# A change to a kernel

A Trainium2 kernel in raw Bass. Each change is traced through the code before it is run; then its result is given, and at the end why.

## The inputs

From the reference program:

~~~python
kernel_name = 'mk_decoder_postln_d1_seqx_r8_675d49'
~~~

The reference program's inputs, by name, type and shape:

~~~text
x: float32 [4, 256, 256]
itok_BxS_13_99985: int32 [4, 256]
ctx_2048: float32 [4, 256, 256]
L0_attn_q_proj: float32 [256, 256]
L0_attn_k_proj: float32 [256, 256]
L0_attn_v_proj: float32 [256, 256]
L0_attn_o_proj: float32 [256, 256]
L0_ffn_Wr: float32 [256, 4]
L0_ffn_br: float32 [4]
L0_ffn_Wg: float32 [4, 256, 1024]
L0_ffn_Wu: float32 [4, 256, 1024]
L0_ffn_Wd: float32 [4, 1024, 256]
~~~

## The kernel

This version passes the check below. Parts that the changes do not touch are left out, as marked.

~~~python
from contextlib import ExitStack
import numpy as np
import concourse.bass as bass
import concourse.mybir as mybir
F32, F16, BF16, I32 = mybir.dt.float32, mybir.dt.float16, mybir.dt.bfloat16, mybir.dt.int32
ALU, ACT, AX = mybir.AluOpType, mybir.ActivationFunctionType, mybir.AxisListType
P = 128
B, S, D = 4, 256, 256
H, DK = 16, 16
E, F = 4, 1024
T = B * S
NT = T // P
TB = S // P
NK = D // P
NF = F // P
NS = NT + E - 1
G = 4
# ... lines 18 to 21 left out
SLOT = 64
ROW = D + 2
VOCAB_PART = 12500 // E
W_SCALE = 256.0
EPS = 1e-5
# ... lines 27 to 34 stand in the diff
NR3 = (E - 1) * T + NS * P
CH = 1024
NCTX = E * NK * D // CH
EW = 2 * NK * F + NF * D
NCH = NCTX + E * EW // CH
RING = 4
# ... lines 41 to 46 stand in the diff
    with ctx:
        def sb(name, shape, dt):
            return ctx.enter_context(nc.sbuf_tensor(name, shape, dt))
        def sem(name):
            return ctx.enter_context(nc.semaphore(name))
        wf_hi = sb("wf_hi", [P, E * EW], F16)
# ... lines 53 to 58 left out
        identF = sb("identF", [P, P], F32)
        identH = sb("identH", [P, P], F16)
        identB = sb("identB", [P, P], BF16)
        before = sb("before", [P, P], F16)
        ones = sb("ones", [P, P], F16)
        maskS = sb("maskS", [P, G, P], BF16)
# ... lines 65 to 81 stand in the diff
        base_e = sb("base_e", [P, E], F32)
        where = sb("where", [P, NS, E], F32)
        pos = sb("pos", [P, NS], F32)
        pos_i = sb("pos_i", [P, NS], I32)
        tile_ge = sb("tile_ge", [P, NS, E - 1], F32)
        tile_e = sb("tile_e", [P, NS], F32)
        tile_i = sb("tile_i", [P, 2, NS], I32)
        wr_sb = sb("wr_sb", [P, NK, E], F32)
        br_sb = sb("br_sb", [P, E], F32)
        lg = sb("lg", [P, NS, E], F32)
        ex = sb("ex", [P, NS, E], F32)
        ohf = sb("ohf", [P, NS, E], F32)
        top = sb("top", [P, NS], F32)
        valid = sb("valid", [P, NS], F32)
        off = sb("off", [P, NS], F32)
# ... lines 97 to 107 left out
        def carve(shape, dt):
            n = int(np.prod(shape))
            size = n * (4 if dt in (F32, I32) else 2)
            a = arena[:, at[0] // 4:(at[0] + size) // 4]
            at[0] += size
            assert at[0] <= ARENA, at[0]
            if dt != F32:
                a = a.bitcast(dt)
            names = "abcd"[:len(shape)]
            return a.rearrange(f"p ({' '.join(names)}) -> p {' '.join(names)}", **dict(zip(names, shape)))
# ... lines 118 to 141 left out
        XS = carve([NS, ROW], F32)
        X2 = carve([NS, ROW], F32)
        a_hi = [carve([NK, P], F16) for _ in range(2)]
        a_lo = [carve([NK, P], F16) for _ in range(2)]
        sg = carve([F], F32)
        hh = carve([F], F32)
# ... lines 148 to 154 stand in the diff
        ps = ctx.enter_context(nc.psum_tensor("ps", [P, 8, 512], F32))
        def ps16(k, rows=slice(0, P)):
            return ps[rows, k, :].bitcast(F16)
        sorted2 = nc.dram_tensor("sorted2", [NS * P, ROW], F32, kind="Internal").ap()
        sorted3 = nc.dram_tensor("sorted3", [NR3, ROW], F32, kind="Internal").ap()
        in_ids, in_wo, in_xtok, in_r = (sem(n) for n in ("in_ids", "in_wo", "in_xtok", "in_r"))
        in_wqkv = [sem(f"in_wqkv{k}") for k in range(NK)]
        in_xT = [sem(f"in_xT{b}") for b in range(B)]
        in_ch = [sem(f"in_ch{r}") for r in range(RING)]
        in_late = [sem(f"in_late{r}") for r in range(LATE)]
        const_z, const_r, const_s, const_m, const_q2, fillrow = (sem(n) for n in (
            "const_z", "const_r", "const_s", "const_m", "const_q2", "fillrow"))
        filled = sem("filled")
        w_hi, w_lo, x_hi, x_lo, c_hi, c_lo = (sem(n) for n in ("w_hi", "w_lo", "x_hi", "x_lo", "c_hi", "c_lo"))
        proj_qk, proj_v, qkv_hi, qkv_lo = (sem(n) for n in ("proj_qk", "proj_v", "qkv_hi", "qkv_lo"))
        kT_rdy, qT_rdy, kT_done, q_even, q_odd = (sem(n) for n in ("kT_rdy", "qT_rdy", "kT_done", "q_even", "q_odd"))
        s_rdy, maxed, m_neg, mT_rdy, mT_done, m_row = (sem(n) for n in (
            "s_rdy", "maxed", "m_neg", "mT_rdy", "mT_done", "m_row"))
        st_rdy, exped, p_lo, av_rdy, o_read, o_norm = (sem(n) for n in (
            "st_rdy", "exped", "p_lo", "av_rdy", "o_read", "o_norm"))
# ... lines 175 to 194 stand in the diff
            return (1, 7, 4, 6)[tt] if tt < 2 * TB else 7
        bank_kT, bank_qT = bank_qk, bank_v
        def bank_mT(b):
# ... lines 198 to 207 left out
        def chunk_src(c):
            return ring[:, (c % RING) * CH:(c % RING + 1) * CH]
        xT_st = ring[:, 0:NK * T].rearrange("p (k t) -> p k t", k=NK)
        wqkv_st = ring[:, NK * T:NK * (T + 3 * D)].rearrange("p (k n) -> p k n", k=NK)
        wo_st = ring[:, NK * (T + 3 * D):NK * (T + 4 * D)].rearrange("p (k n) -> p k n", k=NK)
        xTv_hi = xT_hi[:, :].rearrange("p (k t) -> p k t", k=NK)
# ... lines 214 to 221 stand in the diff
            r = n % RING
            return ring[:, r * CH:(r + 1) * CH], in_ch[r], 16 * (n // RING + 1)
        block = ctx.enter_context(nc.Block())
        @block.sync
        def _(sp):
            sp.dma_start(ids_sb[:, :], ids).then_inc(in_ids, 16)
            sp.dma_start(xT_st[:, :, 0:S], xT[:, :, 0:S]).then_inc(in_xT[0], 16)
            for k in range(NK):
                sp.dma_start(wqkv_st[:, k], wqkvT[:, k]).then_inc(in_wqkv[k], 16)
            for b in range(1, B):
                sp.dma_start(xT_st[:, :, b * S:(b + 1) * S], xT[:, :, b * S:(b + 1) * S]).then_inc(in_xT[b], 16)
            sp.dma_start(wo_st, woT).then_inc(in_wo, 16)
# ... lines 234 to 240 left out
            def load(n):
# ... lines 242 to 253 left out
                dst, arrived, _ = staged(n)
                sp.dma_start(dst, src).then_inc(arrived, 16)
            def max_rows(b):
                sp.wait_ge(mT_done, b + 1)
                for par in range(2):
                    row = par * SLOT + 3 * DK
# ... lines 260 to 273 left out
            sp.wait_ge(scat2, 16 * NT)
            for i in range(NS):
                sp.dma_start(XS[:, i, :], sorted2[i * P:(i + 1) * P, :]).then_inc(ld2[i], 16)
            while n < NCH:
                load(n)
                n += 1
            sp.wait_ge(row_rdy, 1)
            for i in range(NS):
# ... lines 282 to 288 stand in the diff
            links = [0]
            def link(ins):
                links[0] += 1
                ins.then_inc(link_g, 1)
                pool.wait_ge(link_g, links[0])
            g.iota(tiles[:, :], pattern=[[1, NS]], base=0, channel_multiplier=0,
# ... lines 295 to 301 stand in the diff
            g.memset(reset_e[:, :, :], 1.0)
            g.memset(ones[:, :].bitcast(F32), float(np.array([0x3C003C00], np.uint32).view(np.float32)[0]))
            g.memset(identH[:, :].bitcast(F32), 0.0)
# ... lines 305 to 310 stand in the diff
                g.memset(Qs[j][:, :, 3, :], 0.0)
                g.memset(Ks[j][:, :, 3, :], 0.0)
            link(g.affine_select(out=identH[:, :], in_=identH[:, :], compare_op=ALU.not_equal, fill=1.0,
                                 base=0, pattern=[[-1, P]], channel_multiplier=1))
# ... lines 315 to 320 left out
            g.affine_select(out=identB[:, :], in_=identB[:, :], compare_op=ALU.not_equal, fill=1.0,
                            base=0, pattern=[[-1, P]], channel_multiplier=1)
            g.affine_select(out=maskS[:, :, :], in_=maskS[:, :, :], compare_op=ALU.is_ge, fill=NEG,
                            base=0, pattern=[[0, G], [-1, P]], channel_multiplier=1).then_inc(const_m, 1)
            g.memset(identF[:, :], 0.0)
            link(g.memset(maskT[:, :, :].bitcast(F32), 0.0))
            g.affine_select(out=identF[:, :], in_=identF[:, :], compare_op=ALU.not_equal, fill=1.0,
                            base=0, pattern=[[-1, P]], channel_multiplier=1)
            g.affine_select(out=maskT[:, :, :], in_=maskT[:, :, :], compare_op=ALU.is_ge, fill=NEG,
                            base=0, pattern=[[0, G], [1, P]], channel_multiplier=-1).then_inc(const_m, 1)
# ... lines 331 to 343 left out
            def scatter2(b):
                for j in range(TB):
                    tt = TB * b + j
                    pool.wait_ge(x1_rdy, tt + 1)
                    g.indirect_dma_start(sorted2[:, :], bass.IndirectOffsetOnAxis(ap=pos_i[:, tt:tt + 1], axis=0),
                                         X1[:, tt, :], None, bounds_check=NS * P - 1,
                                         oob_is_err=False).then_inc(scat2, 16)
            for n in range(STEPS):
# ... lines 352 to 359 left out
                g.tensor_tensor(Pl[n % 2][:, c], Pf[:, c], Ph[n % 2][:, c], ALU.subtract).then_inc(p_lo, 1)
                if n >= 3 * NG + 1 and n - 3 * NG - 1 < B - 2:
                    if n == 3 * NG + 1:
                        pool.wait_ge(filled, 32)
                        pool.wait_ge(pos_rdy, 1)
                    scatter2(n - 3 * NG - 1)
            pool.wait_ge(mv1, NT - TB)
            inv_std(mv[:, :, 1], TB, rs1)
            scatter2(B - 2)
            pool.wait_ge(mv1, NT)
# ... lines 370 to 386 stand in the diff
                pool.wait_ge(ve3, i + 1)
                g.tensor_tensor(rstd[:, p:p + 1], veps[:, p:p + 1], minus_half[:, 0:1], ALU.pow).then_inc(rs3, 1)
                pool.wait_ge(f3, i + 1)
                g.indirect_dma_start(out, bass.IndirectOffsetOnAxis(ap=out_i[:, p:p + 1], axis=0),
                                     fin[p], None, bounds_check=T - 1,
                                     oob_is_err=False).then_inc(scat_out[p], 16)
# ... lines 393 to 397 left out
        def _(act):
# ... lines 399 to 483 left out
            def exps_router(part):
                first, last = PARTS[part]
# ... lines 486 to 490 left out
            for s in range(NS + 6):
# ... lines 492 to 501 left out
                if 0 <= i < NS:
# ... lines 503 to 505 left out
                    a.activation(sg[:, 0:D], ps[:, 2, 0:D], ACT.Silu, scale=1 / W_SCALE).then_inc(sg2, 1)
                i = s - 2
                if 0 <= i < NS:
# ... lines 509 to 511 left out
                    a.activation(h_hi[:, 0:NK], ps[:, 3, 0:D].rearrange("p (k t) -> p k t", k=NK),
                                 ACT.Copy).then_inc(h2hi, 1)
                i = s - 5
                if 0 <= i < NS:
                    act.wait_ge(x2T_rdy, i + 1)
                    if i >= 1:
# ... lines 518 to 531 stand in the diff
                    act.wait_ge(gu_b, i - 1)
                a.activation(a_hi[p], ps[:, 6, 0:D].rearrange("p (k t) -> p k t", k=NK), ACT.Copy).then_inc(a3hi, 1)
            def silu(i, half):
                act.wait_ge((gu_a, gu_b)[half], i + 1)
                if not (isinstance(i, int) and i < 1):
                    act.wait_ge(h3, 2 * i + half - 1)
                a.activation(sg[:, half * 512:(half + 1) * 512], ps[:, 2 * half, :], ACT.Silu,
                             scale=1 / W_SCALE).then_inc(sg3, 1)
            def h_hi3(i):
                act.wait_ge(h3T, i + 1)
                if not (isinstance(i, int) and i < 1):
                    act.wait_ge(y3, i)
# ... lines 544 to 551 stand in the diff
                if not last:
                    x_hi3(i + 1, 1 - p)
                silu(i, 1)
# ... lines 555 to 561 stand in the diff
            tile(NS - 1, (NS - 1) % 2, last=True)
            act.wait_ge(y3, NS - 1)
            for c in range(2):
                act.wait_ge(endT, c + 1)
                a.activation(h_hi[:, 4 * c:4 * c + 4], ps[:, 4 + c, :].rearrange("p (k t) -> p k t", t=P),
                             ACT.Copy).then_inc(end_hi, 1)
        @block.vector
        def _(dve):
            v = nc.vector
            links = [0]
            def link(ins):
                links[0] += 1
                ins.then_inc(link_v, 1)
                dve.wait_ge(link_v, links[0])
            def split_lo(n):
                dve.wait_ge(c_hi, n + 1)
# ... lines 578 to 585 stand in the diff
                link(v.tensor_tensor(tile_ge[:, :, :], tiles[:, :].unsqueeze(2).to_broadcast([P, NS, E - 1]),
                                     end_e[:, 0:E - 1].unsqueeze(1).to_broadcast([P, NS, E - 1]), ALU.is_ge))
                link(v.reduce_sum(tile_e[:, :], tile_ge[:, :, :], AX.X))
                v.tensor_copy(tile_i[:, which, :], tile_e[:, :]).then_inc(tile_rdy, 1)
            def running():
                link(v.tensor_tensor_scan(run[:, :, :].rearrange("p e i -> p (e i)"),
                                          reset[:, :, :].rearrange("p e i -> p (e i)"),
                                          cnt[:, :, :].rearrange("p e i -> p (e i)"), 0.0, ALU.mult, ALU.add))
            def counts():
                dve.wait_ge(cnt_rdy, 1)
                v.tensor_copy(cum[:, 0:NT, :], ps[:, 7, 0:NT * E].rearrange("p (i e) -> p i e", e=E))
                v.tensor_copy(cnt[:, :, 0:NT], ps[:, 7, 256:256 + NT * E].rearrange("p (i e) -> p e i", e=E)
                              ).then_inc(cnt_sb, 1)
            def slots():
                link(v.tensor_tensor(base_e[:, :], end_e[:, :], nt_e[:, :], ALU.subtract))
                link(v.tensor_tensor(run[:, :, 0:NT], run[:, :, 0:NT], cnt[:, :, 0:NT], ALU.subtract))
                link(v.scalar_tensor_tensor(out=run[:, :, 0:NT], in0=base_e[:, :].unsqueeze(2).to_broadcast([P, E, NT]),
                                            scalar=float(P), in1=run[:, :, 0:NT], op0=ALU.mult, op1=ALU.add))
                link(v.tensor_tensor(where[:, 0:NT, :], cum[:, 0:NT, :],
                                     run[:, :, 0:NT].rearrange("p e i -> p i e"), ALU.add))
# ... lines 606 to 658 stand in the diff
                                     jump[:, 0:E - 1].unsqueeze(1).to_broadcast([P, NS, E - 1]), ALU.mult))
                link(v.reduce_sum(tile_row[:, :], tile_ge[:, :, :], AX.X))
                v.tensor_tensor(row_i[:, :], tile_row[:, :], steps[:, :], ALU.add).then_inc(row_rdy, 1)
# ... lines 662 to 667 left out
            v.tensor_tensor(oh[:, 0:NT, :].rearrange("p i e -> p e i"), ge[:, 0:E, :], ge[:, 1:E + 1, :],
                            ALU.subtract).then_inc(oh_rdy, 1)
# ... lines 670 to 705 left out
            def maxima(b, g):
                n = NG * b + g
                dst = Mx[:, :, :, 2 * g:2 * g + 2].rearrange("p t r a -> p t a r")
# ... lines 709 to 730 left out
            def outputs(b, g):
# ... lines 732 to 742 left out
                dst = On[:, :, g * G * DK:(g + 1) * G * DK]
                for q in range(TB):
                    ins = v.tensor_tensor(dst[:, q].rearrange("p (a c) -> p a c", c=DK), Oa[:, q * G:(q + 1) * G, :],
# ... lines 746 to 800 left out
            for step in range(STEPS):
# ... lines 802 to 825 left out
                if 1 <= step < STEPS - 1 and n < ATT_CHUNKS:
                    split_lo(n)
                    n += 1
                if projected_at(step) is not None:
                    proj_lo(projected_at(step))
# ... lines 831 to 837 stand in the diff
            stats1(B - 2)
            norm1(B - 2)
            o_lo(B - 1)
            split_lo(n)
# ... lines 842 to 844 left out
            norm1(B - 1)
            while n < NCH - LAST:
                split_lo(n)
# ... lines 848 to 860 stand in the diff
                                    a_hi[s % 2], ALU.subtract).then_inc(a2lo, 1)
                j = s - 3
                if 0 <= j < NS:
# ... lines 864 to 866 left out
                    v.scalar_tensor_tensor(out=res[j % 2], in0=ps[:, (4, 7)[j % 2], 0:D], scalar=inv,
                                           in1=XS[:, j, 0:D], op0=ALU.mult, op1=ALU.add).then_inc(r2, 1)
# ... lines 869 to 879 left out
                if 0 <= i < NS:
                    dve.wait_ge(h2hi, i + 1)
                    v.tensor_tensor(h_lo[:, 0:NK], ps[:, 3, 0:D].rearrange("p (k t) -> p k t", k=NK),
                                    h_hi[:, 0:NK], ALU.subtract).then_inc(h2lo, 1)
                if 0 <= j < NS:
                    dve.wait_ge(bn2, j + 1)
                    v.bn_aggr(mv[:, j % 2, :], st[:, j % 2, :]).then_inc(mv2, 1)
                i = s - 4
                if 0 <= i < NS:
# ... lines 889 to 904 stand in the diff
                                a_hi[p], ALU.subtract).then_inc(a3lo, 1)
            def gated(i, half):
                dve.wait_ge(sg3, 2 * i + half + 1)
                if not (isinstance(i, int) and i < 1):
                    dve.wait_ge(h3T, i)
                v.scalar_tensor_tensor(out=hh[:, half * 512:(half + 1) * 512], in0=ps[:, 2 * half + 1, :], scalar=inv,
                                       in1=sg[:, half * 512:(half + 1) * 512],
                                       op0=ALU.mult, op1=ALU.mult).then_inc(h3, 1)
            def h_lo3(i):
                dve.wait_ge(h3hi, i + 1)
                v.tensor_tensor(h_lo, ps[:, 4:6, :].rearrange("p c (k t) -> p (c k) t", t=P), h_hi,
                                ALU.subtract).then_inc(h3lo, 1)
            def statistics(i, p, scattered):
                row = XS[:, bass.ds(i, 1), :].rearrange("p o d -> p (o d)")
                dve.wait_ge(y3, i + 1)
                if scattered is not None:
                    dve.wait_ge(scat_out[p], 16 * scattered)
                v.scalar_tensor_tensor(out=res[p], in0=ps[:, 7, 0:D], scalar=row[:, D + 1:D + 2],
                                       in1=row[:, 0:D], op0=ALU.mult, op1=ALU.add).then_inc(r3, 1)
                dve.wait_ge(r3, i + 1)
                v.bn_stats(st[:, p, :], res[p]).then_inc(bn3, 1)
                dve.wait_ge(bn3, i + 1)
                v.tensor_copy(out_i[:, p:p + 1], row[:, D:D + 1])
                v.bn_aggr(mv[:, p, :], st[:, p, :]).then_inc(mv3, 1)
            def finish(i, p):
                dve.wait_ge(rs3, i + 1)
# ... lines 931 to 950 stand in the diff
            tile(NS - 1, 0, last=True, scattered=(NS - 2) // 2)
            for c in range(2):
                dve.wait_ge(end_hi, c + 1)
                v.tensor_tensor(h_lo[:, 4 * c:4 * c + 4], ps[:, 4 + c, :].rearrange("p (k t) -> p k t", t=P),
                                h_hi[:, 4 * c:4 * c + 4], ALU.subtract).then_inc(end_lo, 1)
# ... lines 956 to 959 left out
        def _(pe):
            t = nc.tensor
            def count(bank, first, last):
                n = (last - first) * E
# ... lines 964 to 969 stand in the diff
                        last = t.matmul(dst, xs(k), ws(k), start=(k == 0 and m == 0), stop=(k == nk - 1 and m == 2))
                return last
            def keep_warm(n, moving, bank=6):
                for _ in range(n):
                    t.matmul(ps[:, bank, 0:moving.shape[-1]], ones[:, :], moving, start=True, stop=True)
            pe.wait_ge(const_r, 1)
            pe.wait_ge(oh_rdy, 1)
# ... lines 977 to 1060 left out
            def values(b, g):
# ... lines 1062 to 1070 left out
                for i in range(G):
                    h = G * g + i
                    for qt, parts in ((0, ((0, 0),)), (1, ((1, 0), (2, 1)))):
                        dst = ps[:, 6, (qt * G + i) * w:(qt * G + i + 1) * w]
# ... lines 1075 to 1156 left out
            experts = [pe.value_load(tile_i[0:1, 0, i:i + 1], min_val=0, max_val=E - 1) for i in range(NS)]
# ... lines 1158 to 1160 left out
            for s in range(NS + 7):
# ... lines 1162 to 1169 left out
                if 0 <= i < NS:
                    if i == 0:
                        pe.wait_ge(c_lo, CTX_AT + NCTX)
                    expert = experts[i]
# ... lines 1174 to 1188 left out
                if 0 <= i < NS:
                    expert = experts[i]
# ... lines 1191 to 1205 left out
                if 0 <= i < NS:
                    if i == 0:
                        pe.wait_ge(in_r, 32)
# ... lines 1209 to 1237 stand in the diff
                    at_ = lambda k, n=n: expert * EW + (n * NK + k) * F + half * 512
                    last = three(ps[:, 2 * half + n, :], lambda k: a_hi[p][:, k], lambda k: a_lo[p][:, k],
                                 lambda k: wf_hi[:, bass.ds(at_(k), 512)],
                                 lambda k: wf_lo[:, bass.ds(at_(k), 512)], NK)
# ... lines 1242 to 1248 stand in the diff
                                       identF[:, :])
# ... lines 1250 to 1290 stand in the diff
                last = t.transpose(ps[:, 4 + k // 4, (k % 4) * P:(k % 4 + 1) * P], hh[:, k * P:(k + 1) * P],
                                   identF[:, :])
                if k % 4 == 3:
                    last.then_inc(endT, 1)
            pe.wait_ge(a3lo, NS)
            keep_warm(WARM_END, wf_hi[:, 0:512])
            pe.wait_ge(mv3, NS - 1)
# ... lines 1298 to 1304 left out
def kernel(x, itok_BxS_13_99985, ctx_2048, L0_attn_q_proj, L0_attn_k_proj, L0_attn_v_proj, L0_attn_o_proj,
# ... lines 1306 to 1315 left out
    wf = [np.concatenate([chunked(np.asarray(w)[e]).reshape(P, -1) for w in (L0_ffn_Wg, L0_ffn_Wu, L0_ffn_Wd)],
                         axis=1) for e in range(E)]
# ... lines 1318 to 1336 left out
~~~

## The check

Each version is built for the chip and then run in the instruction-level simulator with its race detector on. The run must end, and the outputs must be finite and agree with the reference within bounds. A version can fail by a data race, a semaphore race, a deadlock, NaN or inf, wrong values, a read of memory that it has not written, or a refusal by the build. The simulator fills memory that was never written with NaN and refuses most reads of bytes that still belong to an earlier tile.

## Change 1, to the kernel above

~~~diff
--- before.py
+++ after.py
@@ -27,8 +27,9 @@
 NEG = -3.0e38
 PAD_TOKEN = 4096.0
 NOWHERE = 8192.0
-PARTS = ((0, 7), (7, NS))
-PART_BANK = (6, 1)
+PARTS = ((0, 4), (4, 8), (8, 10), (10, NS))
+PART_BANK = (6, 1, 6, 1)
+WIDE = max(b - a for a, b in PARTS) + 1
 PEEL = 4
 LOOPS = (NS - 1 - PEEL) // 2
 assert PEEL + 2 * LOOPS + 1 == NS
@@ -41,6 +42,8 @@
 LATE = 7
 LAST = 5
 WARM_START, WARM_GAP, WARM_END = 30, 8, 5
+WARM_SCATTER, WARM_LOAD = 10, 6
+SCATTER_LAG = PARTS[0][1] + 3
 DOWN = 2 * NK * F
 def build(nc, x_tok, xT, ids, wqkvT, woT, ctxT, Wr, br, Wf, out):
     ctx = ExitStack()
@@ -65,17 +68,18 @@
         maskT = sb("maskT", [P, G, P], BF16)
         fill = sb("fill", [P, ROW], F32)
         steps = sb("steps", [P, NS], F32)
-        region = sb("region", [P, E], F32)
         tiles = sb("tiles", [P, NS], F32)
-        reset = sb("reset", [P, E, NS], F32)
+        reset = sb("reset", [P, E, NT], F32)
         reset_e = sb("reset_e", [P, NS, E], F32)
-        cum = sb("cum", [P, NS, E], F32)
+        region_h = sb("region_h", [P, WIDE, E], F16)
+        oh_sum = sb("oh_sum", [P, len(PARTS), E], F16)
+        cum = sb("cum", [P, NT, E], F32)
         minus_half = sb("minus_half", [P, NS], F32)
         ids_sb = sb("ids_sb", [P, NT], I32)
         ge = sb("ge", [P, E + 1, NT], F32)
         oh = sb("oh", [P, NS, E], F16)
-        cnt = sb("cnt", [P, E, NS], F32)
-        run = sb("run", [P, E, NS], F32)
+        cnt = sb("cnt", [P, E, NT], F32)
+        run = sb("run", [P, E, NT], F32)
         over = sb("over", [P, E, NT], F32)
         nt_e = sb("nt_e", [P, E], F32)
         end_e = sb("end_e", [P, E], F32)
@@ -148,7 +152,6 @@
         h_hi = carve([NF, P], F16)
         h_lo = carve([NF, P], F16)
         x2T = carve([NK, P], F32)
-        xrow = carve([D], F32)
         res = [carve([D], F32) for _ in range(2)]
         fin = [carve([D], F32) for _ in range(2)]
         late = [carve([CH], F32) for _ in range(LATE)]
@@ -175,20 +178,21 @@
         oT_rdy, oT_hi, oT_lo, wo_rdy, res1, bn1, mv1, rs1, x1_rdy = (sem(n) for n in (
             "oT_rdy", "oT_hi", "oT_lo", "wo_rdy", "res1", "bn1", "mv1", "rs1", "x1_rdy"))
         link_v, link_g = sem("link_v"), sem("link_g")
-        oh_rdy, cnt_rdy, cnt_sb, pos_rdy, tile_rdy = (sem(n) for n in ("oh_rdy", "cnt_rdy", "cnt_sb", "pos_rdy", "tile_rdy"))
+        oh_rdy, sum_rdy, cnt_rdy, cnt_sb, pos_rdy, tile_rdy = (sem(n) for n in (
+            "oh_rdy", "sum_rdy", "cnt_rdy", "cnt_sb", "pos_rdy", "tile_rdy"))
         scat2, scat3 = sem("scat2"), sem("scat3")
         scat_out = [sem(f"scat_out{i}") for i in range(2)]
         ld2 = [sem(f"ld2_{i}") for i in range(NS)]
-        ld3 = [sem(f"ld3_{i}") for i in range(PEEL + 2)]
+        ld3 = [sem(f"ld3_{i}") for i in range(NS)]
         a2T, a2hi, a2lo, z_rdy, sg2, h2, h2T, h2hi, h2lo, y2, r2, bn2, mv2, rs2, x2_rdy, x2T_rdy, x2T_sb, lg_rdy = (
             sem(n) for n in ("a2T", "a2hi", "a2lo", "z_rdy", "sg2", "h2", "h2T", "h2hi", "h2lo", "y2", "r2", "bn2", "mv2",
                              "rs2", "x2_rdy", "x2T_rdy", "x2T_sb", "lg_rdy"))
-        lg_sb, ex_rdy, w_rdy, row_rdy = (sem(n) for n in ("lg_sb", "ex_rdy", "w_rdy", "row_rdy"))
+        lg_sb, ex_rdy, w_rdy, row_rdy, valid_rdy = (sem(n) for n in ("lg_sb", "ex_rdy", "w_rdy", "row_rdy", "valid_rdy"))
         p_lo_last = sem("p_lo_last")
         endT, end_hi, end_lo = sem("endT"), sem("end_hi"), sem("end_lo")
-        a3T, a3hi, a3lo, gu_a, gu_b, sg3, h3, h3T, h3hi, h3lo, y3, r3, bn3, mv3, ve3, xrow_rdy, rs3, f3 = (
+        a3T, a3hi, a3lo, gu_a, gu_b, sg3, h3, h3T, h3hi, h3lo, y3, r3, bn3, mv3, ve3, rs3, f3 = (
             sem(n) for n in ("a3T", "a3hi", "a3lo", "gu_a", "gu_b", "sg3", "h3", "h3T", "h3hi", "h3lo", "y3",
-                             "r3", "bn3", "mv3", "ve3", "xrow_rdy", "rs3", "f3"))
+                             "r3", "bn3", "mv3", "ve3", "rs3", "f3"))
         def bank_qk(tt):
             return (0, 2, 3, 5)[tt] if tt < 2 * TB else 0
         def bank_v(tt):
@@ -214,8 +218,14 @@
         xTv_lo = xT_lo[:, :].rearrange("p (k t) -> p k t", k=NK)
         ATT_CHUNKS = NCH - LATE - RING
         CTX_AT = 8
-        ORDER = list(range(NCTX, NCH))
-        ORDER = ORDER[:CTX_AT] + list(range(NCTX)) + ORDER[CTX_AT:]
+        per = EW // CH
+        gate_up_of = [[NCTX + e * per + c for c in range(DOWN // CH)] for e in range(E)]
+        down_of = [[NCTX + e * per + c for c in range(DOWN // CH, per)] for e in range(E)]
+        ORDER = (gate_up_of[0] + gate_up_of[1] + list(range(NCTX)) + gate_up_of[2] + down_of[0] + gate_up_of[3] +
+                 down_of[1] + down_of[2] + down_of[3])
+        assert ORDER.index(NCTX - 1) == CTX_AT + NCTX - 1
+        assert min(ORDER.index(c) for c in gate_up_of[3] + down_of[3]) >= ATT_CHUNKS
+        assert all(ORDER.index(c) < NCH - LAST for e in range(E) for c in gate_up_of[e])
         def staged(n):
             if n >= NCH - LATE:
                 return late[n - (NCH - LATE)], in_late[n - (NCH - LATE)], 16
@@ -282,7 +292,7 @@
                 row = sp.value_load(row_i[0:1, i:i + 1], min_val=0, max_val=NR3 - P)
                 if i == 0:
                     sp.wait_ge(scat3, 16 * NS)
-                sp.dma_start(XS[:, i, :], sorted3[bass.ds(row, P), :]).then_inc(ld3[min(i, PEEL + 1)], 16)
+                sp.dma_start(XS[:, i, :], sorted3[bass.ds(row, P), :]).then_inc(ld3[i], 16)
         @block.gpsimd
         def _(pool):
             g = nc.gpsimd
@@ -295,7 +305,7 @@
                    allow_small_or_imprecise_dtypes=True)
             g.iota(steps[:, :], pattern=[[P, NS]], base=0, channel_multiplier=0,
                    allow_small_or_imprecise_dtypes=True)
-            g.iota(region[:, :], pattern=[[T, E]], base=0, channel_multiplier=0,
+            g.iota(region_h[:, :, :], pattern=[[0, WIDE], [T // P, E]], base=0, channel_multiplier=0,
                    allow_small_or_imprecise_dtypes=True)
             g.memset(cnt[:, :, :], 0.0)
             g.memset(reset[:, :, :], 1.0)
@@ -305,6 +315,7 @@
             link(g.memset(before[:, :].bitcast(F32), 0.0))
             g.memset(reset[:, :, 0:1], 0.0)
             g.memset(reset_e[:, :, 0:1], 0.0)
+            g.memset(region_h[:, WIDE - 1, :], 0.0)
             g.affine_select(out=before[:, :], in_=before[:, :], compare_op=ALU.is_ge, fill=1.0,
                             base=0, pattern=[[-1, P]], channel_multiplier=1).then_inc(const_r, 1)
             for j in range(2):
@@ -370,17 +381,28 @@
             inv_std(mv[:, :, 1], TB, rs1)
             scatter2(B - 1)
             for i in range(NS):
+                pool.wait_ge(ld2[i], 16)
+            g.tensor_scalar(valid[:, :], XS[:, :, D], float(T), None, ALU.is_lt).then_inc(valid_rdy, 1)
+            g.tensor_copy(X2[:, :, D:D + 1], XS[:, :, D:D + 1]).then_inc(valid_rdy, 1)
+            pool.wait_ge(valid_rdy, 1)
+            g.tensor_scalar(off[:, :], valid[:, :], -NOWHERE, NOWHERE, ALU.mult, ALU.add).then_inc(valid_rdy, 1)
+            pool.wait_ge(valid_rdy, 3)
+            def scatter3(i):
+                part = sum(i >= b for _, b in PARTS)
+                pool.wait_ge(pos_rdy, part + 2)
+                pool.wait_ge(w_rdy, part + 1)
+                g.indirect_dma_start(sorted3[:, :], bass.IndirectOffsetOnAxis(ap=pos_i[:, i:i + 1], axis=0),
+                                     X2[:, i, :], None, bounds_check=NR3 - 1,
+                                     oob_is_err=False).then_inc(scat3, 16)
+            for i in range(NS):
                 pool.wait_ge(mv2, i + 1)
                 link(g.tensor_scalar(veps[:, i % 2:i % 2 + 1], mv[:, i % 2, 1:2], EPS, None, ALU.add))
                 g.tensor_tensor(rstd[:, i % 2:i % 2 + 1], veps[:, i % 2:i % 2 + 1], minus_half[:, 0:1],
                                 ALU.pow).then_inc(rs2, 1)
-            for part, (first, last) in enumerate(PARTS):
-                pool.wait_ge(pos_rdy, part + 2)
-                pool.wait_ge(w_rdy, part + 1)
-                for i in range(first, last):
-                    g.indirect_dma_start(sorted3[:, :], bass.IndirectOffsetOnAxis(ap=pos_i[:, i:i + 1], axis=0),
-                                         X2[:, i, :], None, bounds_check=NR3 - 1,
-                                         oob_is_err=False).then_inc(scat3, 16)
+                if i >= SCATTER_LAG:
+                    scatter3(i - SCATTER_LAG)
+            for i in range(NS - SCATTER_LAG, NS):
+                scatter3(i)
             def back(i, p):
                 pool.wait_ge(mv3, i + 1)
                 g.tensor_scalar(veps[:, p:p + 1], mv[:, p, 1:2], EPS, None, ALU.add).then_inc(ve3, 1)
@@ -518,14 +540,10 @@
                         act.wait_ge(lg_rdy, i)
                     a.activation(x2T, ps[:, 5, 0:D].rearrange("p (k t) -> p k t", k=NK),
                                  ACT.Copy).then_inc(x2T_sb, 1)
-                for part, (_, last) in enumerate(PARTS[:-1]):
+                for part, (_, last) in enumerate(PARTS):
                     if s == last + 6:
                         exps_router(part)
             exps_router(len(PARTS) - 1)
-            def x_row(i):
-                act.wait_ge(a3T, i)
-                a.activation(xrow, XS[:, bass.ds(i, 1), 0:D].rearrange("p o d -> p (o d)"),
-                             ACT.Copy).then_inc(xrow_rdy, 1)
             def x_hi3(i, p):
                 act.wait_ge(a3T, i + 1)
                 if not (isinstance(i, int) and i < 2):
@@ -544,8 +562,6 @@
                 a.activation(h_hi, ps[:, 4:6, :].rearrange("p c (k t) -> p (c k) t", t=P),
                              ACT.Copy).then_inc(h3hi, 1)
             def tile(i, p, first=False, last=False):
-                if not isinstance(i, int):
-                    x_row(i + 1)
                 silu(i, 0)
                 if not first:
                     h_hi3(i - 1)
@@ -555,7 +571,6 @@
             x_hi3(0, 0)
             for i in range(PEEL):
                 tile(i, i % 2, first=i == 0)
-            act.wait_ge(ld3[PEEL + 1], 16 * (NS - PEEL - 1))
             with act.Fori(0, LOOPS) as it:
                 for p in range(2):
                     tile(2 * it + PEEL + p, p)
@@ -578,8 +593,8 @@
                 v.scalar_tensor_tensor(out=chunk_dst(ORDER[n], False), in0=staged(n)[0], scalar=W_SCALE,
                                        in1=chunk_dst(ORDER[n], True), op0=ALU.mult,
                                        op1=ALU.subtract).then_inc(c_lo, 1)
-            def slot_tiles(which, n):
-                link(v.tensor_tensor(over[:, :, :], run[:, :, n - 1:n].to_broadcast([P, E, NT]),
+            def slot_tiles(which, totals):
+                link(v.tensor_tensor(over[:, :, :], totals.to_broadcast([P, E, NT]),
                                      steps[:, 0:NT].unsqueeze(1).to_broadcast([P, E, NT]), ALU.is_gt))
                 link(v.reduce_sum(nt_e[:, :], over[:, :, :], AX.X))
                 link(v.tensor_tensor_scan(end_e[:, :], reset[:, 0, 1:1 + E], nt_e[:, :], 0.0, ALU.mult, ALU.add))
@@ -606,53 +621,49 @@
                 link(v.tensor_tensor(where[:, 0:NT, :], where[:, 0:NT, :], oh[:, 0:NT, :], ALU.mult))
                 link(v.reduce_sum(pos[:, 0:NT], where[:, 0:NT, :], AX.X))
                 v.tensor_copy(pos_i[:, 0:NT], pos[:, 0:NT]).then_inc(pos_rdy, 1)
-            def logits(part):
-                r = slice(*PARTS[part])
-                n = r.stop - r.start
-                dve.wait_ge(lg_rdy, r.stop)
+            def counted(part):
+                n = PARTS[part][1] - PARTS[part][0]
+                return ps[:, PART_BANK[part], 256:256 + (n + 1) * E].rearrange("p (i e) -> p i e", e=E)
+            def route(part):
+                first, last = PARTS[part]
+                r, n = slice(first, last), last - first
+                dve.wait_ge(lg_rdy, last)
                 dve.wait_ge(in_r, 32)
-                v.tensor_scalar(valid[:, r], XS[:, r, D], float(T), None, ALU.is_lt)
-                v.tensor_copy(X2[:, r, D:D + 1], XS[:, r, D:D + 1])
                 link(v.tensor_tensor(lg[:, r, :], ps[:, PART_BANK[part], 0:n * E].rearrange("p (i e) -> p i e", e=E),
                                      br_sb[:, :].unsqueeze(1).to_broadcast([P, n, E]), ALU.add))
                 link(v.tensor_reduce(top[:, r], lg[:, r, :], AX.X, ALU.max))
-                v.tensor_tensor(lg[:, r, :], lg[:, r, :], top[:, r].unsqueeze(2).to_broadcast([P, n, E]),
-                                ALU.subtract).then_inc(lg_sb, 1)
-            def top_expert(part):
-                r = slice(*PARTS[part])
-                n = r.stop - r.start
-                dve.wait_ge(lg_sb, part + 1)
-                link(v.tensor_scalar(ohf[:, r, :], lg[:, r, :], 0.0, None, ALU.is_ge))
+                peak = top[:, r].unsqueeze(2).to_broadcast([P, n, E])
+                link(v.tensor_tensor(ohf[:, r, :], lg[:, r, :], peak, ALU.is_ge))
                 link(v.tensor_tensor_scan(where[:, r, :].rearrange("p i e -> p (i e)"),
                                           reset_e[:, r, :].rearrange("p i e -> p (i e)"),
                                           ohf[:, r, :].rearrange("p i e -> p (i e)"), 0.0, ALU.mult, ALU.add))
                 link(v.scalar_tensor_tensor(out=ohf[:, r, :], in0=where[:, r, :], scalar=1.0, in1=ohf[:, r, :],
                                             op0=ALU.is_equal, op1=ALU.mult))
+                if part == 0:
+                    dve.wait_ge(valid_rdy, 3)
                 v.tensor_tensor(oh[:, r, :], ohf[:, r, :], valid[:, r].unsqueeze(2).to_broadcast([P, n, E]),
                                 ALU.mult).then_inc(oh_rdy, 1)
-            def top_weight(part):
-                r = slice(*PARTS[part])
-                dve.wait_ge(ex_rdy, part + 1)
-                v.tensor_scalar(off[:, r], valid[:, r], -NOWHERE, NOWHERE, ALU.mult, ALU.add)
-                link(v.reduce_sum(top[:, r], ex[:, r, :], AX.X))
-                link(v.reciprocal(top[:, r], top[:, r]))
-                v.tensor_scalar(X2[:, r, D + 1], top[:, r], 1 / W_SCALE, None, ALU.mult).then_inc(w_rdy, 1)
+                v.tensor_tensor(lg[:, r, :], lg[:, r, :], peak, ALU.subtract).then_inc(lg_sb, 1)
+                if part + 1 < len(PARTS):
+                    dve.wait_ge(oh_rdy, part + 2)
+                    with nc.allow_low_precision(reason="whole numbers up to NS are exact in float16"):
+                        v.tensor_reduce(oh_sum[:, part, :], oh[:, 0:last, :].rearrange("p i e -> p e i"), AX.X,
+                                        ALU.add).then_inc(sum_rdy, 1)
             def places(part):
                 first, last = PARTS[part]
                 r, n = slice(first, last), last - first
                 dve.wait_ge(cnt_rdy, part + 2)
-                dve.wait_ge(scat2, 16 * NT)
-                v.tensor_copy(cnt[:, :, r], ps[:, PART_BANK[part], 256:256 + n * E].rearrange("p (i e) -> p e i", e=E))
-                link(v.tensor_tensor(cum[:, r, :], ps[:, PART_BANK[part], 0:n * E].rearrange("p (i e) -> p i e", e=E),
-                                     region[:, :].unsqueeze(1).to_broadcast([P, n, E]), ALU.add))
-                running()
-                link(v.tensor_tensor(cum[:, r, :], cum[:, r, :], cnt[:, :, r].rearrange("p e i -> p i e"),
-                                     ALU.subtract))
-                link(v.tensor_tensor(where[:, r, :], cum[:, r, :],
-                                     run[:, :, r].rearrange("p e i -> p i e"), ALU.add))
-                link(v.tensor_tensor(where[:, r, :], where[:, r, :], oh[:, r, :], ALU.mult))
+                if part == 0:
+                    dve.wait_ge(scat2, 16 * NT)
+                link(v.tensor_tensor(where[:, r, :], counted(part)[:, 0:n, :], oh[:, r, :], ALU.mult))
                 link(v.reduce_sum(pos[:, r], where[:, r, :], AX.X))
                 v.tensor_tensor(pos_i[:, r], pos[:, r], off[:, r], ALU.add).then_inc(pos_rdy, 1)
+            def top_weight(part):
+                r = slice(*PARTS[part])
+                dve.wait_ge(ex_rdy, part + 1)
+                link(v.reduce_sum(top[:, r], ex[:, r, :], AX.X))
+                link(v.reciprocal(top[:, r], top[:, r]))
+                v.tensor_scalar(X2[:, r, D + 1], top[:, r], 1 / W_SCALE, None, ALU.mult).then_inc(w_rdy, 1)
             def tile_rows():
                 link(v.tensor_scalar(jump[:, :], nt_e[:, :], float(-P), float(T), ALU.mult, ALU.add))
                 link(v.tensor_tensor(tile_ge[:, :, :], tile_ge[:, :, :],
@@ -831,7 +842,7 @@
                 if step == 3 * NG - 1:
                     dve.wait_ge(cnt_sb, 1)
                     running()
-                    slot_tiles(0, NT)
+                    slot_tiles(0, run[:, :, NT - 1:NT])
                 elif step == 3 * NG:
                     slots()
             outputs(B - 1, NG - 1)
@@ -848,13 +859,6 @@
                 n += 1
             inv = 1 / W_SCALE
             for s in range(NS + 6):
-                for part, (_, last) in enumerate(PARTS[:-1]):
-                    if s == last + 6:
-                        logits(part)
-                        top_expert(part)
-                    elif s == last + 7:
-                        top_weight(part)
-                        places(part)
                 if s < NS:
                     dve.wait_ge(a2hi, s + 1)
                     v.tensor_tensor(a_lo[s % 2], ps[:, 0, 0:D].rearrange("p (k t) -> p k t", k=NK),
@@ -889,16 +893,20 @@
                     dve.wait_ge(rs2, i + 1)
                     v.tensor_scalar(X2[:, i, 0:D], res[i % 2], mv[:, i % 2, 0:1], rstd[:, i % 2:i % 2 + 1],
                                     ALU.subtract, ALU.mult).then_inc(x2_rdy, 1)
+                for part, (_, last) in enumerate(PARTS):
+                    if s == last + 6:
+                        route(part)
+                    elif s == last + 7:
+                        places(part)
+                        top_weight(part)
             last = len(PARTS) - 1
-            logits(last)
-            top_expert(last)
+            places(last - 1)
+            top_weight(last - 1)
+            route(last)
+            places(last)
             top_weight(last)
-            places(last)
-            slot_tiles(1, NS)
+            slot_tiles(1, counted(last)[:, PARTS[last][1] - PARTS[last][0], :].unsqueeze(2))
             tile_rows()
-            while n < NCH:
-                split_lo(n)
-                n += 1
             def x_lo3(i, p):
                 dve.wait_ge(a3hi, i + 1)
                 v.tensor_tensor(a_lo[p], ps[:, 6, 0:D].rearrange("p (k t) -> p k t", k=NK),
@@ -931,20 +939,30 @@
                 dve.wait_ge(mv3, i + 1)
                 v.tensor_scalar(fin[p], res[p], mv[:, p, 0:1], rstd[:, p:p + 1],
                                 ALU.subtract, ALU.mult).then_inc(f3, 1)
-            def tile(i, p, first=False, last=False, scattered=None):
+            def tile(i, p, last=False, scattered=None):
                 gated(i, 0)
-                if not first:
-                    h_lo3(i - 1)
+                h_lo3(i - 1)
                 if not last:
                     x_lo3(i + 1, 1 - p)
                 gated(i, 1)
-                if not first:
-                    statistics(i - 1, 1 - p, scattered)
-                if not first and not last:
+                statistics(i - 1, 1 - p, scattered)
+                if not last:
                     finish(i - 1, 1 - p)
             x_lo3(0, 0)
-            for i in range(PEEL):
-                tile(i, i % 2, first=i == 0, scattered=(i - 1) // 2 if i >= 3 else None)
+            for _ in range(2):
+                split_lo(n)
+                n += 1
+            gated(0, 0)
+            x_lo3(1, 1)
+            for _ in range(2):
+                split_lo(n)
+                n += 1
+            gated(0, 1)
+            while n < NCH:
+                split_lo(n)
+                n += 1
+            for i in range(1, PEEL):
+                tile(i, i % 2, scattered=(i - 1) // 2 if i >= 3 else None)
             with dve.Fori(0, LOOPS) as it:
                 for p in range(2):
                     tile(2 * it + PEEL + p, p, scattered=it + (PEEL + p - 1) // 2)
@@ -964,6 +982,22 @@
                 onehot = oh[:, first:last, :].rearrange("p i e -> p (i e)")
                 t.matmul(ps[:, bank, 0:n], before[:, :], onehot, start=True, stop=True)
                 t.matmul(ps[:, bank, 256:256 + n], ones[:, :], onehot, start=True, stop=True).then_inc(cnt_rdy, 1)
+            def rank(part):
+                first, last = PARTS[part]
+                n = last - first
+                dst = ps[:, PART_BANK[part], 256:256 + (n + 1) * E].rearrange("p (i e) -> p i e", e=E)
+                pe.wait_ge(oh_rdy, part + 2)
+                t.matmul(dst, ones[:, :], region_h[:, WIDE - 1 - n:WIDE, :], start=True, stop=False)
+                if part:
+                    pe.wait_ge(sum_rdy, part)
+                    t.matmul(dst, ones[:, :], oh_sum[:, part - 1, :].unsqueeze(1).to_broadcast([P, n + 1, E]),
+                             start=False, stop=False)
+                t.matmul(dst[:, 0:n, :], before[:, :], oh[:, first:last, :], start=False, stop=False)
+                for j in range(n):
+                    last_one = t.matmul(dst[:, j + 1:n + 1, :], ones[:, :],
+                                        oh[:, first + j, :].unsqueeze(1).to_broadcast([P, n - j, E]),
+                                        start=False, stop=j == n - 1)
+                last_one.then_inc(cnt_rdy, 1)
             def three(dst, x_h, x_l, w_h, w_l, nk):
                 for k in range(nk):
                     for m, (xs, ws) in enumerate(((x_h, w_h), (x_h, w_l), (x_l, w_h))):
@@ -1209,29 +1243,22 @@
                     pe.wait_ge(x2T_sb, i + 1)
                     part = sum(i >= last for _, last in PARTS)
                     bank, col = PART_BANK[part], i - PARTS[part][0]
+                    if part >= 2 and col == 0:
+                        pe.wait_ge(pos_rdy, part)
                     for k in range(NK):
                         last = t.matmul(ps[:, bank, col * E:(col + 1) * E], x2T[:, k], wr_sb[:, k, :],
                                         start=(k == 0), stop=(k == NK - 1))
                     last.then_inc(lg_rdy, 1)
-                for part, (first, last) in enumerate(PARTS[:-1]):
+                for part, (_, last) in enumerate(PARTS):
                     if s == last + 6:
-                        pe.wait_ge(oh_rdy, part + 2)
-                        count(PART_BANK[part], first, last)
-            pe.wait_ge(oh_rdy, len(PARTS) + 1)
-            count(PART_BANK[-1], *PARTS[-1])
-            def expert_of(i):
-                return pe.value_load(tile_i[0:1, 1, bass.ds(i, 1)], min_val=0, max_val=E - 1)
+                        rank(part)
+            rank(len(PARTS) - 1)
             def x_T3(i):
-                if isinstance(i, int):
-                    pe.wait_ge(ld3[i], 16)
-                    rows = XS[:, i, :]
-                else:
-                    pe.wait_ge(xrow_rdy, i - PEEL)
-                    rows = xrow
-                if not (isinstance(i, int) and i < 1):
+                pe.wait_ge(ld3[i], 16)
+                if i >= 1:
                     pe.wait_ge(a3lo, i)
                 for k in range(NK):
-                    last = t.transpose(ps[:, 6, k * P:(k + 1) * P], rows[:, k * P:(k + 1) * P], identF[:, :])
+                    last = t.transpose(ps[:, 6, k * P:(k + 1) * P], XS[:, i, k * P:(k + 1) * P], identF[:, :])
                 last.then_inc(a3T, 1)
             def gate_up(p, half, expert):
                 for n in range(2):
@@ -1242,7 +1269,7 @@
                 last.then_inc((gu_a, gu_b)[half], 1)
             def h_T3(i):
                 pe.wait_ge(h3, 2 * i + 2)
-                if not (isinstance(i, int) and i < 1):
+                if i >= 1:
                     pe.wait_ge(h3lo, i)
                 for k in range(NF):
                     last = t.transpose(ps[:, 4 + k // 4, (k % 4) * P:(k % 4 + 1) * P], hh[:, k * P:(k + 1) * P],
@@ -1250,41 +1277,39 @@
                 last.then_inc(h3T, 1)
             def down(i, expert):
                 pe.wait_ge(h3lo, i + 1)
-                if not (isinstance(i, int) and i < 1):
+                if i == 0:
+                    pe.wait_ge(c_lo, NCH)
+                else:
                     pe.wait_ge(mv3, i)
                 three(ps[:, 7, 0:D], lambda k: h_hi[:, k], lambda k: h_lo[:, k],
                       lambda k: wf_hi[:, bass.ds(expert * EW + DOWN + k * D, D)],
                       lambda k: wf_lo[:, bass.ds(expert * EW + DOWN + k * D, D)], NF).then_inc(y3, 1)
-            def tile(i, p, before=None, first=False, last=False):
-                expert = expert_of(i)
+            def tile(i):
+                p = i % 2
                 pe.wait_ge(a3lo, i + 1)
-                if not first:
+                if i >= 1:
                     pe.wait_ge(h3, 2 * i)
-                gate_up(p, 0, expert)
-                if not first:
+                gate_up(p, 0, experts[i])
+                if i >= 1:
                     h_T3(i - 1)
-                if not last:
+                if i + 1 < NS:
                     x_T3(i + 1)
-                gate_up(p, 1, expert)
-                if not first:
-                    down(i - 1, expert_of(i - 1) if before is None else before)
-                return expert
+                gate_up(p, 1, experts[i])
+                if i >= 1:
+                    down(i - 1, experts[i - 1])
             pe.wait_ge(pos_rdy, len(PARTS) + 1)
-            keep_warm(2 * WARM_GAP, wf_hi[:, 0:512])
+            keep_warm(WARM_SCATTER, wf_hi[:, 0:512])
+            pe.wait_ge(tile_rdy, 2)
+            experts = [pe.value_load(tile_i[0:1, 1, i:i + 1], min_val=0, max_val=E - 1) for i in range(NS)]
             pe.wait_ge(scat3, 16 * NS)
-            keep_warm(WARM_GAP + 2, wf_hi[:, 0:512])
-            pe.wait_ge(tile_rdy, 2)
-            pe.wait_ge(c_lo, NCH)
+            keep_warm(WARM_LOAD, wf_hi[:, 0:512])
+            pe.wait_ge(c_lo, NCH - LAST)
             pe.wait_ge(lg_sb, len(PARTS))
             x_T3(0)
             keep_warm(WARM_GAP // 2, wf_hi[:, 0:512], bank=4)
-            expert = tile(0, 0, first=True)
-            for i in range(1, PEEL):
-                expert = tile(i, i % 2, before=expert)
-            with pe.Fori(0, LOOPS) as it:
-                expert = tile(2 * it + PEEL, 0)
-                tile(2 * it + PEEL + 1, 1, before=expert)
-            expert = tile(NS - 1, (NS - 1) % 2, last=True)
+            for i in range(NS):
+                tile(i)
+            expert = experts[NS - 1]
             pe.wait_ge(h3, 2 * NS)
             pe.wait_ge(h3lo, NS - 1)
             for k in range(NF):
~~~

### Trace

1. Diff in order.
- Constants: PARTS becomes (0,4),(4,8),(8,10),(10,11), PART_BANK (6,1,6,1), WIDE = 5, SCATTER_LAG = 7; NT = 8, NS = 11, E = 4.
- Buffers: `region` goes; `region_h` [P,5,4] F16 and `oh_sum` [P,4,4] F16 arrive; `reset`, `cnt`, `run`, `cum` shrink to NT; `xrow` goes.
- Semaphores: `sum_rdy`, `valid_rdy` arrive, `xrow_rdy` goes, `ld3` has NS entries.
- ORDER is regrouped into each expert's gate/up and down chunks.
- Sync: `ld3[i]` per load.
- Pool: iota and memset of `region_h`; `valid`/`off`/X2 column D move here; `scatter3` enters the mv2 loop.
- Activation: `exps_router` loop over all PARTS; `x_row` goes.
- Vector: `route`, `places`, `top_weight` reordered; `slot_tiles(1, ...)` reads PSUM; last chunk splits move into expert tiles 0 and 1.
- PE: `rank` replaces `count` for the parts; part loop over all PARTS; expert loop unrolled; `c_lo` waits split.

2. Shrunk buffers. Is any still indexed past 8? `slot_tiles` uses `reset[:, 0, 1:1 + E]`, columns 1..4. `running` covers E*NT elements in all three operands. `counts` and `slots` use 0:NT. The old users of columns 8..10 were in the old `places`, which is replaced. Fits.

3. `region_h`. The iota writes T//P*e = 0, 8, 16, 24 in all five rows, then row 4 is zeroed, behind the `link` on `before`. For part 0, n = 4, the slice `WIDE - 1 - n:WIDE` is 0:5; for part 3, n = 1, it is 3:5. A matmul with `ones` sums 128 partitions, giving 1024*e = T*e for tile rows and 0 for the totals row. These numbers are exact in F16. PE waits on `const_r`, which the same Pool stream raises on a later `affine_select`.

4. Pool `valid`. Every `ld2[i]` is waited before XS column D is read. `pool.wait_ge(valid_rdy, 1)` follows two incrementing instructions: could the copy's increment meet it before `valid` lands? The Trainium skill calls the GpSimdE queue strict FIFO, and each core rereads only its own partitions here (`off` from `valid`, row for row), so the skew between cores does not matter. The X2 column D copy is disjoint from the Vector writes to `X2[:, i, 0:D]`. Vector waits `valid_rdy` 3 in part 0, before it reads `valid`.

5. Pool scatter. i = 7 calls `scatter3(0)`, waiting `pos_rdy` 2 and `w_rdy` 1. Can Vector get there without Pool's i = 8? Vector at s = 11 does x2 for i = s-4 = 7, needing `rs2` 8, which Pool gives just before the scatter; then `places(0)` and `top_weight(0)` follow in the same s. i = 10 reaches `scatter3(3)`, still part 0; the tail does 4..10. No cycle.

6. Vector route schedule. `range(NS + 6)` is s = 0..16. s == last+6 gives 10, 14, 16 and 17: part 3 is not reached in the loop. s == last+7 gives 11, 15, 17, 18: parts 0 and 1 only. After the loop come `places(2)`, `top_weight(2)`, `route(3)`, `places(3)`, `top_weight(3)`. Each part runs once. Activation also loops to 16, so `exps_router(3)` is called once, after the loop.

7. PE schedule. The loop there is `for s in range(NS + 7):`, so s = 0..17. The changed lines are `for part, (_, last) in enumerate(PARTS):` and, under the unchanged `if s == last + 6:`, `rank(part)`. The hits are s = 10, 14, 16 and, for last = 11, s = 17. Then the statement after the loop is `rank(len(PARTS) - 1)`, again part 3. The previous code used `PARTS[:-1]` here, so its last `count` came only after the loop. Does anything printed between skip one call? The `for part` sits at the body level of the s loop, not under `if 0 <= i < NS`, and `rank` has no guard. Part 3 is therefore ranked twice.

8. Waits of the second `rank(3)`. `pe.wait_ge(oh_rdy, part + 2)` is 5; increments are one initial plus four routes, so it was already met for the first call. `pe.wait_ge(sum_rdy, part)` is 3, also met by routes 0..2. Neither wait depends on any Vector read after the first `rank(3)`. The second call thus starts its matmuls right behind the first, writing bank 1 columns 256..264.

9. Readers of that bank. `places(3)` waits `cnt_rdy` 5: one from `count` at the start, four from ranks 0..3 in the loop. It then reads `counted(part)[:, 0:n, :]` from bank 1. `slot_tiles(1, counted(last)...)` later reads the totals there with `tensor_tensor`. The second rank raises `cnt_rdy` to 6, for which nobody waits. So its `start=True` matmul, its `oh_sum` matmul, its `before` matmul and its step matmul are unordered against both Vector reads. After the first of these the columns hold only region values until the remaining matmuls land.

10. Could it be harmless because the final values are equal? No: during the rewrite the sums are partial, and the Trainium skill says a TensorE write and a VectorE read on the same bank and quadrant at once is a collision, not arbitrated. With nothing ordering the pair, a race detector reports it whatever the timing.

11. Semaphore view of `cnt_rdy`: all increments come from PE matmuls, which the Trainium skill says complete in program order, so the fifth precedes the sixth and the wait on 5 is met only by the first part 3 rank. Not a semaphore race.

12. Earlier reuse of banks. Tile 8 (part 2, col 0) waits `pos_rdy` 2, after `places(0)` read bank 6; tile 10 waits `pos_rdy` 3, after `places(1)` read bank 1. PE waits at tiles 8 and 10 need Vector s = 11 and s = 15, which need only ranks issued at s = 10 and s = 14. Ordered, and no cycle.

13. Accumulation inside one `rank`: the first matmul with `start=True` covers n+1 rows, the others add into these rows or subsets of them. Logits of the part are complete in the same bank and are not accumulated further. `oh_sum` holds prefix sums through tile last-1, written before `sum_rdy`. Values hold.

14. Tail of PE. `c_lo` NCH-LAST before tile 0 and NCH before `down(0)`; Vector splits the last five before `tile(1)`, and those need `h3` 2 only for `h_T3(0)`. The asserts keep all gate/up chunks before NCH-LAST. The new per-tile `ld3[i]` waits need 16 each. The Activation chunk order is left out.

15. Forecast: the build should go through and the run should reach the end of the router. There the repeated `rank(3)` writes bank 1 while Vector's `places(3)` and `slot_tiles(1, ...)` read it, with no wait between. This is present on every schedule and is met before any output, so a data race on PSUM is the expected first failure; wrong places would be its consequence at second rank.

Verdict before the run: it fails with a data race (chance of passing: 5 in 100).

### Result

The version failed with a data race.

~~~text
PsumBankConflict: PSUM bank conflict (core 0): DVE READ(ps) and the earlier PE WRITE(ps) both use PSUM bank 1, partitions 0-31, and nothing orders them: the earlier instruction is PE instruction #1422 and engine DVE is only synchronized with PE instructions through #1418.
Prior Instruction I-4138 :  PE Matmult out=[dt.float32@ps_set+772:[[4096, 128], [1, 4]]] in=[dt.float16@oh_set+40:[[44, 128], [1, 4]], dt.float16@ones_set:[[128, 128], [1, 128]]] start_tensor_calc=False stop_tensor_calc=True tile_size=(128, 128) tile_position=(0, 0)  update:S[cnt_rdy]++1
Current Instruction I-1886 : DVE TensorTensor wait:S[cnt_rdy]>=5 out=[dt.float32@where_set+40:[[44, 128], [1, 4]]] in=[dt.float32@ps_set+768:[[4096, 128], [1, 4]], dt.float16@oh_set+40:[[44, 128], [1, 4]]] op=AluOpType.mult  update:S[link_v]++1
~~~

## Trying a fix

Step 7 found this fault. I-4138, PE #1422, is the repeated `rank(3)`'s closing matmul into bank 1; the first call's closing matmul supplies the `cnt_rdy` 5 on which I-1886 in `places(3)` waits, so DVE is synchronized only through PE #1418. Part 3 needs one rank.

~~~diff
--- before.py
+++ after.py
@@ -1250,5 +1250,5 @@
                                         start=(k == 0), stop=(k == NK - 1))
                     last.then_inc(lg_rdy, 1)
-                for part, (_, last) in enumerate(PARTS):
+                for part, (_, last) in enumerate(PARTS[:-1]):
                     if s == last + 6:
                         rank(part)
~~~

The loop now ranks parts 0 to 2, and the call after it ranks part 3 once, at the same point in the stream. `cnt_rdy` ends at 5, which `places(3)` awaits, and the next writer of bank 1, `gate_up`, comes after `tile_rdy` 2. No wait loses its increment. The remaining risk is the expert phase, which the first fault may have hidden: the late chunk splits, the left-out Activation order and the unrolled PE tiles. Chance of passing: 86 in 100.

The patched version passed the check.

The pass confirms that one `rank(3)` suffices: `cnt_rdy` still reaches 5 and the run ends with right values. It also covers, in the simulator, the late chunk splits, the left-out Activation order and the unrolled PE tiles that the forecast named as risks; the patched version was not run on a chip. The patch cures the fault. It gives up nothing of the change, since the call after the loop still ranks part 3.

## Why change 1 failed

The rule that decides is the message's: two engines may not use the same bank and partitions with nothing ordering them. Before the change, `enumerate(PARTS[:-1])` on PE left the last part to the single call after the loop, so `cnt_rdy` reached its awaited value only after all writes of that part.

A chip could be harmed (not run): such a collision is not arbitrated, as step 10 says; it raises an error and can return wrong data, and the rewrite also exposes partial sums.

The trace in hindsight. The forecast was right. Steps 7 to 9 decided it, and the message names the `places(3)` read; the `slot_tiles` read of step 9 is likely exposed too. False words:
- Step 1, "into expert tiles 0 and 1": all five late splits on Vector stand before its `tile(1)`, around the two halves of tile 0.
- Step 2, "were in the old `places`": `slot_tiles(1, NS)` also read `run` column 10.
- Step 8, "columns 256..264": the slice ends at 264, so 256 to 263.
- Step 12, "need only ranks": `places(0)` also waits `scat2` 128.
- Step 14, "need `h3` 2 only for `h_T3(0)`": `tile(1)` on PE waits `h3` 2 as well, and the splits wait `c_hi`.

The patched version's pass settles in the simulator the bank reuse of step 12 and the Pool waits of step 4. Step 14 leaves Activation's chunk order open, as left out; the pass covers it there.

To carry over. When a loop over parts drops its `[:-1]` while a call after the loop still handles the last part, compare `last + 6` with each engine's own `range`: here `NS + 7` on PE reaches it and `NS + 6` elsewhere does not. Then check whether any wait covers the extra call's PSUM writes.
